# A change to a kernel

A Trainium2 kernel in raw Bass. Each change is traced through the code before it is run; then its result is given, and at the end why.

## The inputs

The reference program's inputs, by name, type and shape:

~~~text
x: float32 [6250, 256]
src: int32 [200000]
dst: int32 [200000]
edge_attr_3: float32 [200000, 3]
L0_gnn_W: float32 [256, 256]
L0_gnn_a_src: float32 [8, 32]
L0_gnn_a_dst: float32 [8, 32]
L0_gnn_edge_W: float32 [256, 3]
L0_gnn_edge_b: float32 [256]
L0_gnn_bias: float32 [256]
L0_mix_Wq: float32 [256, 256]
L0_mix_bq: float32 [256]
L0_mix_Wk: float32 [256, 256]
L0_mix_bk: float32 [256]
L0_mix_Wv: float32 [256, 256]
L0_mix_bv: float32 [256]
L0_mix_Wo: float32 [256, 256]
L0_mix_bo: float32 [256]
L0_mix_W1: float32 [256, 1024]
L0_mix_b1: float32 [1024]
L0_mix_W2: float32 [1024, 256]
L0_mix_b2: float32 [256]
L0_mix_ln1_g: float32 [256]
L0_mix_ln1_b: float32 [256]
L0_mix_ln2_g: float32 [256]
L0_mix_ln2_b: float32 [256]
L0_ffn_W1: float32 [256, 1024]
L0_ffn_b1: float32 [1024]
L0_ffn_Wg: float32 [1024, 8]
L0_ffn_bg: float32 [8]
L0_ffn_Wd: float32 [8, 1024, 256]
L0_ffn_bd: float32 [8, 256]
~~~

## The kernel

This version passes the check below. Parts that the changes do not touch are left out, as marked.

~~~python
from contextlib import ExitStack
import concourse.bass as bass
from concourse import mybir
F32 = mybir.dt.float32
BF16 = mybir.dt.bfloat16
I32 = mybir.dt.int32
I16 = mybir.dt.int16
ALU = mybir.AluOpType
ACT = mybir.ActivationFunctionType
X = mybir.AxisListType.X
ds = bass.ds
N, C, H, D, FF, NE = 6250, 256, 8, 32, 1024, 8
E = 200000
P = 125
T = N // P
# ... lines 16 to 19 left out
SE = 512
NS_USED = -(-E // SE)
NCH = 1568
NS = NCH // 4
EP = NCH * 128
ITEMS = NS_USED + T - 1
G = 4
NG = ITEMS // G
assert NG * G == ITEMS
ITP = 456
EB = 4
JE = ITEMS // EB
assert JE * EB == ITEMS
# ... lines 33 to 44 stand in the diff
GBC = 28
NT2 = (N + NE * 127) // 128
SROW = C + 4
XROW = SROW + 1
SK = 5
BIG = 1e30
# ... lines 51 to 55 left out
def wait(eng, sem, value):
    if isinstance(value, int) and value <= 0:
        return
    eng.wait_ge(sem, value)
def pipelined(eng, n, stages):
    top = max(lag for lag, _ in stages)
    def step(s):
        for lag, fn in stages:
            if not isinstance(s, int) or 0 <= s - lag < n:
                fn(s - lag)
    for s in range(top + 1):
# ... lines 67 to 71 left out
def unrolled(n, stages):
    top = max(lag for lag, _ in stages)
    for s in range(n + top):
        for lag, fn in stages:
            if 0 <= s - lag < n:
                fn(s - lag)
def build_program(nc, io):
    stack = ExitStack()
    with stack:
        def sem(name):
            return stack.enter_context(nc.semaphore(name))
        def sems(name, n=2):
            return [sem(f"{name}{i}") for i in range(n)]
        def sb(name, shape, dt=F32, at=stack):
            return at.enter_context(nc.sbuf_tensor(name, shape, dt))
        bank = [stack.enter_context(nc.psum_tensor(f"bank{i}", [128, 512], F32)) for i in range(8)]
        h_tab = nc.dram_tensor("h_tab", (N, HR), F32).ap()
        hsplit = nc.dram_tensor("hsplit", (T, P, 3 * C), BF16).ap()
        attrx = nc.dram_tensor("attrx", (24, EP), BF16).ap()
        dst16 = nc.dram_tensor("dst16", (EP,), I16).ap()
# ... lines 92 to 95 left out
        ident = sb("ident", [128, 128])
        r1 = sb("r1", [128, T * HO])
        al = sb("al", [128, NCH * H])
# ... lines 99 to 105 left out
        ew_bf = sb("ew_bf", [56, C], BF16)
# ... lines 107 to 118 left out
        consts_in, x_in, wa_in, edges_in, wkv_in = sem("consts_in"), sems("x_in", XC), sem("wa_in"), sem("edges_in"), sem("wkv_in")
        edges_ready, attr_cast = sem("edges_ready"), sem("attr_cast")
        own_step = sem("own_step")
        items_ready, edges_stored, routed_filled, fill_ready = sem("items_ready"), sem("edges_stored"), sem("routed_filled"), sem("fill_ready")
        setup_mm, setup_ev = sem("setup_mm"), sem("setup_ev")
# ... lines 124 to 165 left out
        at = [bs[0:P, 2000 + C * u:2000 + C * (u + 1)] for u in range(2)]
# ... lines 167 to 185 left out
        mem_e = ExitStack()
        dstb = [sb(f"dstb{b}", [P, SE], I16, mem_e) for b in range(EB)]
        att = [sb(f"att{b}", [56, SE], BF16, mem_e) for b in range(EB)]
        hbt = sb("hbt", [P, HT, 3, C], BF16, mem_e)
        oneh_t = [sb(f"oneh_t{q}", [P, SE], BF16, mem_e) for q in range(2)]
        enc = [sb(f"enc{q}", [128, KC, SE], at=mem_e) for q in range(2)]
        prod = [sb(f"prod{q}", [128, KC, SE], at=mem_e) for q in range(2)]
        hsel = sb("hsel", [128, G, 32], at=mem_e)
        tbase = sb("tbase", [128, T], at=mem_e)
        iota_n = sb("iota_n", [128, P], at=mem_e)
        spare = (RING - RING_B) * 4 * HR
        apad = [al[:, spare + 896 + 128 * q:spare + 1024 + 128 * q] for q in range(2)]
        pen = [al[:, spare + 1408 + 129 * q:spare + 1408 + 129 * (q + 1)] for q in range(2)]
        small = [al[:, spare + 128 * n + 32 * (n // 3):spare + 128 * (n + 1) + 32 * (n // 3)] for n in range(6)]
        dtile = [sb(f"dtile{q}", [128, 4], at=mem_e) for q in range(NDT)]
        dist = [sb(f"dist{q}", [128, 4, P], at=mem_e) for q in range(2)]
        oneh = [sb(f"oneh{q}", [128, 4, P], at=mem_e) for q in range(NM)]
        msg = [sb(f"msg{q}", [128, 4, HO], at=mem_e) for q in range(NM - 1)] + [al[:, spare + 1666:spare + 1666 + 4 * HO].rearrange("p (c w) -> p c w", c=4)]
# ... lines 204 to 212 stand in the diff
        top = sb("top", [1, H], at=mem_e)
        dl = sb("dl", [1, 2, H], at=mem_e)
        fac = sb("fac", [P, H], at=mem_e)
        mem_e.close()
        gather_mem.close()
        acc = r1[0:P, 0:T * HO].rearrange("p (t c) -> p t c", t=T)
# ... lines 219 to 222 left out
        dn = sb("dn", [P, 2, 2, H], at=mem_d)
# ... lines 224 to 247 left out
        lgs = al[:, 7296:7296 + W2T]
        lsum = al[:, 7552:7552 + NE]
        hT = al[:, 2176:2176 + JF * 256].rearrange("p (j n) -> p j n", j=JF)
        xdT = al[:, 4352:4352 + KC * 256].rearrange("p (k n) -> p k n", k=KC)
        bdr = al[:, 4864:4864 + NE * C]
        node_in = sem("node_in")
        var_ready = sem("var_ready")
        xn_ready, xT_done, xnT_ready, zeros_set = sem("xn_ready"), sem("xT_done"), sem("xnT_ready"), sem("zeros_set")
        h_mm, hs_copied, h_stored, hb_stored = sem("h_mm"), sem("hs_copied"), sems("h_stored", NHP), sems("hb_stored", NHP)
        hb1_ready, pool_step, hb_ready, kv_mm = sem("hb1_ready"), sem("pool_step"), sem("hb_ready"), sem("kv_mm")
        kv_added, k_exped, kphi_ready, kv_acc = sem("kv_added"), sem("k_exped"), sem("kphi_ready"), sem("kv_acc")
        kv_summed = sem("kv_summed")
        went_on = sem("went_on")
        idx_in, gathered, asrc_kept = sems("idx_in"), sems("gathered", NGS), sem("asrc_kept")
        tables_in, tables_made, tables_stored, dst_in = sem("tables_in"), sem("tables_made"), sem("tables_stored"), sem("dst_in")
        wb_in = sem("wb_in")
        q_ready, q_exped, qphi_ready = sem("q_ready"), sem("q_exped"), sem("qphi_ready")
        n_ready, den_step, at_ready = sem("n_ready"), sem("den_step"), sem("at_ready")
        t_ready, atT_ready, o_ready, y1_read, y1_ready = sem("t_ready"), sem("atT_ready"), sem("o_ready"), sem("y1_read"), sem("y1_ready")
        ln1_var, ln1_sd, ln_step, yn_ready = sem("ln1_var"), sem("ln1_sd"), sem("ln_step"), sem("yn_ready")
        st_ready = sem("st_ready")
        yT_done, ynT_ready, f_mm, f_relu, g_ready = sem("yT_done"), sem("ynT_ready"), sem("f_mm"), sem("f_relu"), sem("g_ready")
# ... lines 270 to 282 stand in the diff
        srow_ready, sidx_ready, scattered = sem("srow_ready"), sem("sidx_ready"), sems("scattered", SK)
        xg_in, xgn_ready, xo_ready, gT_done, gT_ready, gh_mm, gh_gelu, y_ready = sems("xg_in"), sem("xgn_ready"), sem("xo_ready"), sem("gT_done"), sem("gT_ready"), sem("gh_mm"), sem("gh_gelu"), sem("y_ready")
        og_ready, oidx_ready, out_stored = sem("og_ready"), sem("oidx_ready"), sems("out_stored")
        x_t = io["x"].rearrange("(p t) c -> p t c", p=P)
# ... lines 287 to 290 left out
        def item_regs(eng, which, first, count=4):
            top = [NS - 1, T - 1][which]
            return nc.values_load_multi_w_load_instructions(
                items[0:1, ds(which * ITP + first, count)], engines=[eng.engine], min_val=0, max_val=top,
                skip_runtime_bounds_check_because="the table is built within these bounds")[1]
# ... lines 296 to 302 left out
        attr_f = al[:, 784:784 + 4704].rearrange("p (k j) -> p k j", k=3)
        attr_b = [al[:, 5488 + 2352 * n:5488 + 2352 * (n + 1)].bitcast(BF16).rearrange("p (k j) -> p k j", k=3) for n in range(3)]
# ... lines 305 to 314 left out
        cols = "p (c i h) -> p h i c"
        A0, A1, B0, B1, B2 = 128, 256, 384, 392, 400
        @block.sync
        def _(sp):
# ... lines 319 to 334 left out
            def load_idx(g):
# ... lines 336 to 339 left out
                for i in range(G):
                    sp.dma_start(idx[g % 2][:, 4 * i:4 * i + 4], io["src_s"][ds(s[i], 1)].rearrange("s p c -> p (s c)")).then_inc(idx_in[g % 2], 16)
            def load_links(g):
                s = item_regs(sp, 0, G * g)
                wait(sp, x_dif, g - 1)
                for i in range(G):
                    for c in range(4):
                        row = 32 * c + H * i
                        sp.dma_start(pen[g % 2][row:row + H, 1:128], pen_d[ds(s[i] * SE + 128 * c + 1, 127)].partition_broadcast(H)).then_inc(links_in[g % 2], 16)
                    for a in range(2):
                        at0 = 1 + 4 * i if a == 0 else 13 - 4 * i
                        sp.dma_start(link[g % 2][32 * a:32 * a + 1, :, :, at0:at0 + 4], links[ds(s[i], 1), 2 * a:2 * a + 2]).then_inc(links_in[g % 2], 16)
# ... lines 352 to 363 left out
            sp.dma_start(links.rearrange("(p s) k h c -> p s k h c", s=4), tabx).then_inc(tables_stored, 16)
            sp.wait_ge(tables_stored, 32)
            sp.wait_ge(zeroed, CLEARS)
            for g in range(2, NG + 2):
# ... lines 368 to 374 stand in the diff
            sp.dma_start(bdr, io["bd"].rearrange("o c -> (o c)").partition_broadcast(128)).then_inc(wr_in, 16)
            sp.dma_start(bg[:, :], io["bg"]).then_inc(wr_in, 16)
            sp.dma_start(b1f[:, :], io["b1f"]).then_inc(wr_in, 16)
            sp.dma_start(routec[:, :], io["routec"]).then_inc(wr_in, 16)
            def x2_load(i):
                wait(sp, x2_step, 8 * i - 4)
                sp.dma_start(xa[:, :, :], accd_t[:, ds(2 * i, 2), :]).then_inc(xa_in, 16)
# ... lines 382 to 384 left out
            def x_load(j):
                for u in range(2):
                    wait(sp, xo_ready, 2 * j + u - 1)
                    sp.dma_start(xg[u][:, :], routed[ds((2 * j + u) * 128, 128), :]).then_inc(xg_in[u], 16)
# ... lines 389 to 392 left out
        def _(pool):
# ... lines 394 to 403 left out
            for t in range(T):
# ... lines 405 to 407 left out
                pool.tensor_tensor(hr, hr, hp[:, 1, :], ALU.subtract).then_inc(pool_step, 1)
# ... lines 409 to 418 left out
            def gather(n):
# ... lines 420 to 423 left out
                wait(pool, msg_ready, n - RING + 1)
# ... lines 425 to 432 left out
            def clear(a, value):
                pool.memset(a, value).then_inc(zeroed, 1)
                cleared[0] += 1
                pool.wait_ge(zeroed, cleared[0])
            for q in range(2):
                clear(pen[q][:, 0:129:128], 0.0)
# ... lines 439 to 445 stand in the diff
            for n in range(RING_B, RING_B + 4):
                gather(n)
# ... lines 448 to 454 stand in the diff
                pool.wait_ge(rstd_ready, 2 * i + 1)
                pool.tensor_tensor(mvr[:, :, 1], mvr[:, :, 1], half_c[0:P, 0:1].to_broadcast([P, 2]), ALU.pow).then_inc(rstd_ready, 1)
            pipelined(pool, SB, [(0, d_rstd)])
# ... lines 458 to 487 left out
        def _(act):
            act.dma_start(ident[:, :], io["ident"]).then_inc(wa_in, 16)
# ... lines 490 to 494 left out
            def a_xnT(t):
                act.wait_ge(xT_done, t + 1)
                act.activation(xnT[:, :, t * P:(t + 1) * P], bank[t % 2][:, 0:KC * P].rearrange("p (k n) -> p k n", k=KC), ACT.Copy).then_inc(xnT_ready, 1)
            def a_h(t):
# ... lines 499 to 507 left out
                act.activation(hb[p][:, u, 0, :].rearrange("p (k h d) -> p h k d", k=KC, h=H), hn.rearrange("p h (k d) -> p h k d", k=KC), ACT.Copy).then_inc(hs_copied, 1)
# ... lines 509 to 516 left out
            def attr_part(n):
                wait(act, edges_ready, n + 1 if n else 0)
                act.activation(attr_b[n], attr_f, ACT.Copy).then_inc(attr_cast, 1)
# ... lines 520 to 538 left out
            act.dma_start(iota_i[:, :], io["iota_items"].partition_broadcast(64)).then_inc(consts_in, 16)
            act.dma_start(dlast_i, io["dst_last"]).then_inc(consts_in, 16)
            for t in range(T):
                a_exp(t)
                if t == 5:
                    act.wait_ge(edges_ready, 1)
                    act.dma_start(dst16.rearrange("(p j) -> p j", p=128), dst_s).then_inc(edges_stored, 16)
# ... lines 546 to 549 left out
                if t == 17:
# ... lines 551 to 553 left out
                    for q, (part, _) in enumerate(COMBO):
                        act.dma_start(attrx[3 * q:3 * q + 3, :].rearrange("k (p j) -> p k j", p=128), attr_b[part]).then_inc(edges_stored, 16)
# ... lines 556 to 571 left out
            def b_atT(i):
                act.wait_ge(t_ready, i + 1)
                wait(act, o_ready, i)
                act.activation(atT[:, :, :, :].rearrange("p u k n -> p (u k n)"), bank[3][:, 0:4 * P], ACT.Copy).then_inc(atT_ready, 1)
# ... lines 576 to 583 left out
            def f_ynT(i):
                act.wait_ge(yT_done, i + 1)
                wait(act, f_mm, JF * i)
                act.activation(ynT.rearrange("p k n -> p (k n)"), bank[0][:, 0:KC * W2T], ACT.Copy).then_inc(ynT_ready, 1)
# ... lines 588 to 596 left out
            def f_load_x(i):
                wait(act, acc_ready, 2 * i)
                act.dma_start(xr[:, :, :], x_t[:, ds(2 * i, 2), :]).then_inc(xr_in, 16)
            def f_store(i):
                act.wait_ge(acc_ready, 2 * i + 2)
                act.dma_start(acc_t[:, ds(2 * i, 2), :], ac[:, :, :]).then_inc(acc_stored, 16)
            unrolled(SB, [(6, f_store), (5, f_load_x), (0, f_sd1), (5, f_sd2), (3, f_relu_), (2, f_ynT)])
            act.wait_ge(acc_stored, 16 * SB)
            act.wait_ge(edges_stored, 16 * (len(COMBO) + 1))
# ... lines 606 to 614 stand in the diff
                with act.If(t != before):
# ... lines 616 to 622 stand in the diff
                m.then_inc(enc_ready, 1)
# ... lines 624 to 630 stand in the diff
                act.activation(dtile[n % NDT][:, :], dst_f[:, ds(4 * s, 4)], ACT.Identity, bias=tbase[:, ds(t, 1)]).then_inc(dt_ready, 1)
            def m_oneh(n):
                q = n % 2
                act.wait_ge(dt_ready, n + 1)
                wait(act, oneh_ready, n - 1)
                for c in range(4):
# ... lines 637 to 660 stand in the diff
                return (k - lag) // G if k >= lag and (k - lag) % G == 0 and (k - lag) // G < NG else None
            act.dma_start(hsel[:, :, :].rearrange("p i c -> p (i c)"), io["hsel"]).then_inc(wb_in, 16)
            act.dma_start(tbase[:, :], io["tbase"]).then_inc(wb_in, 16)
            act.dma_start(iota_n[:, :], io["node_row"].partition_broadcast(128)).then_inc(wb_in, 16)
            load_tile(0)
            s0, t0 = item_regs(act, 0, 0, EB), item_regs(act, 1, 0, EB)
            for b in range(EB):
                load_item(b, s0[b])
# ... lines 669 to 702 stand in the diff
            def d_xT(i):
                act.wait_ge(xdt_done, i + 1)
                wait(act, dh_mm, JF * i)
                act.activation(xdT[:, :, 0:W2T], bank[0][:, 0:KC * W2T].rearrange("p (k n) -> p k n", k=KC), ACT.Copy).then_inc(xdT_ready, 1)
# ... lines 707 to 715 left out
            def d_rows(r):
                for k in range(SK):
                    wait(act, scattered[k], 16 * r)
                    act.activation(srow[k][:, :], x2[:, ds(SK * r + k, 1), 0:XROW].rearrange("p t c -> p (t c)"), ACT.Copy).then_inc(srow_ready, 1)
            pipelined(act, T // SK, [(0, d_rows)])
            def x_T(i):
                act.wait_ge(gT_done, i + 1)
                wait(act, gh_mm, JF * i)
                act.activation(xdT.rearrange("p k n -> p (k n)"), bank[0][:, :], ACT.Copy).then_inc(gT_ready, 1)
# ... lines 725 to 731 left out
        def _(pe):
# ... lines 733 to 820 left out
            def f_T(i):
                wait(pe, ynT_ready, i)
                for u in range(2):
                    pe.wait_ge(yn_ready, 2 * i + u + 1)
                    for k in range(KC):
                        m = pe.transpose(bank[0][:, k * W2T + u * P:k * W2T + (u + 1) * P], yn[u][:, k * 128:(k + 1) * 128], ident[0:P, 0:P])
# ... lines 827 to 841 left out
            unrolled(SB, [(2, f_T), (4, lambda i: f_out(i, 0))] +
                      [st for j in range(JF) for st in ([(4, lambda i, j=j: f_out(i, j + 1))] if j < JF - 1 else []) + [(3, lambda i, j=j: f_hid(i, j))]])
            pe.wait_ge(zeroed, CLEARS)
# ... lines 845 to 855 stand in the diff
                pe.wait_ge(node_in, (t & 63) * 16 + 16)
                wait(pe, prod_ready, n - 1)
# ... lines 858 to 874 stand in the diff
                for k in range(KC):
                    for c in range(4):
                        pe.matmul(bank[7][32 * c:32 * c + 32, 0:128], hsel[:, i, :], prod[n % 2][:, k, c * 128:(c + 1) * 128], start=(i == 0 and k == 0), stop=False, skip_group_check=True)
# ... lines 878 to 933 stand in the diff
                wait(pe, xdT_ready, i)
                for u in range(2):
                    pe.wait_ge(xd_ready, 2 * i + u + 1)
                    for k in range(KC):
                        m = pe.transpose(bank[0][:, k * W2T + u * P:k * W2T + (u + 1) * P], xd[u][:, k * 128:(k + 1) * 128], ident[0:P, 0:P])
# ... lines 939 to 946 left out
            def d_part(i):
                wait(pe, lgs_ready, i)
                pe.wait_ge(dh_gelu, JF * i + JF)
                for j in range(JF):
                    g = j % 4
                    m = pe.matmul(bank[3][32 * g:32 * g + 32, 0:W2T], wgt[:, j, :], hT[:, j, 0:W2T], start=(j < 4), stop=(j >= 4), skip_group_check=True)
# ... lines 953 to 991 left out
        def _(v):
            k_own = [0]
            def own(m):
                k_own[0] += 1
                m.then_inc(own_step, 1)
                v.wait_ge(own_step, k_own[0])
            def a_stats(c):
# ... lines 999 to 1008 left out
                v.scalar_tensor_tensor(xr_[:, cs], xr_[:, cs], 1.0 / C, xtmp[0][:, cs], ALU.mult, ALU.add).then_inc(var_ready, 1)
# ... lines 1010 to 1013 left out
            def a_xn(t):
                v.tensor_scalar(xt[:, t, :], xt[:, t, :], xm[:, t:t + 1], xr_[:, t:t + 1], ALU.subtract, ALU.mult).then_inc(xn_ready, 1)
# ... lines 1016 to 1087 left out
            for k in range(KC):
                v.tensor_tensor(kvr[:, k, 0:128], bank[6 + k][:, 0:128], kvm[:, 0:128], ALU.mult).then_inc(setup_ev, 1)
                v.tensor_scalar(kvr[:, k, 128:132], kvm[:, 128:132], bank[6 + k][:, 128:129], None, ALU.mult).then_inc(setup_ev, 1)
# ... lines 1091 to 1095 left out
            v.tensor_scalar(pen_s, pen_s, BIG, -BIG, ALU.mult, ALU.add).then_inc(tables_made, 1)
# ... lines 1097 to 1104 left out
            for n in range(4):
                four = tabs[:, n, :].rearrange("p (s c) -> p s c", c=4)
# ... lines 1107 to 1117 left out
            def b_at(i):
# ... lines 1119 to 1127 left out
                for u in range(2):
                    v.wait_ge(den_step, 4 * i + u + 3)
                    v.tensor_tensor(at[u][:, :].rearrange("p (k g d) -> p k g d", k=KC, d=D), num[u][:, :, 0:128].rearrange("p k (g d) -> p k g d", d=D),
                                    den[u][:, 1, :].rearrange("p (k g) -> p k g", k=KC).unsqueeze(3).to_broadcast([P, KC, 4, D]), ALU.mult).then_inc(at_ready, 1)
# ... lines 1132 to 1152 left out
            def f_norm(i):
# ... lines 1154 to 1157 left out
                for u in range(2):
                    v.wait_ge(ln_step, 8 * i + u + 1)
                    v.tensor_scalar(xv[u], xv[u], mv[u][:, 0, 0:1], sd[u][:, 0, 1:2], ALU.subtract, ALU.mult).then_inc(ln_step, 1)
                for u in range(2):
                    v.wait_ge(ln_step, 8 * i + u + 3)
                    v.tensor_tensor(xv[u], xv[u], vec[0:P, 2, :], ALU.mult).then_inc(ln_step, 1)
# ... lines 1164 to 1166 left out
                for u in range(2):
                    v.wait_ge(ln_step, 8 * i + u + 7)
                    wait(v, yT_done, i)
                    v.tensor_scalar(yn[u][:, :], xv[u], 1.0, None, ALU.mult).then_inc(yn_ready, 1)
# ... lines 1171 to 1186 left out
            def f_out(i):
# ... lines 1188 to 1190 left out
                for u in range(2):
                    v.wait_ge(ln2_step, 8 * i + u + 1)
                    v.tensor_scalar(y2[u][:, :], y2[u][:, :], mv[u][:, 1, 0:1], sd[u][:, 1, 1:2], ALU.subtract, ALU.mult).then_inc(ln2_step, 1)
                for u in range(2):
                    v.wait_ge(ln2_step, 8 * i + u + 3)
                    v.tensor_tensor(y2[u][:, :], y2[u][:, :], vec[0:P, 4, :], ALU.mult).then_inc(ln2_step, 1)
# ... lines 1197 to 1203 left out
                    v.tensor_tensor(ac[:, u, :], y2[u][:, :], xr[:, u, :], ALU.add).then_inc(acc_ready, 1)
            unrolled(SB, [(1, f_norm), (0, f_stats), (5, f_out), (4, f_res)])
            v.wait_ge(zeroed, CLEARS)
            v.wait_ge(items_ready, 1)
# ... lines 1208 to 1222 stand in the diff
            def mark(m):
                k_own[0] += 1
                m.then_inc(own_step, 1)
# ... lines 1226 to 1242 stand in the diff
                v.wait_ge(ends_read, g + 1)
                li = link[g % 2]
                flat = "p h j -> p (h j)"
# ... lines 1246 to 1271 stand in the diff
                v.wait_ge(zeroed, CLEARS + 1)
                wait(v, acc_added, G * g)
                a = acc[:, ds(t, 1), :].rearrange("p t (h e) -> p (t h) e", h=H)
                v.tensor_tensor(a, a, fac[:, :].unsqueeze(2).to_broadcast([P, H, D + 1]), ALU.mult).then_inc(acc_scaled, 1)
            def m_msg(n):
# ... lines 1277 to 1288 stand in the diff
                a = acc[:, ds(t, 1), :].rearrange("p t c -> p (t c)")
                v.tensor_tensor(a, a, bank[6][0:P, 0:HO], ALU.add).then_inc(acc_added, 1)
# ... lines 1291 to 1334 stand in the diff
                sums = acc[:, t2, :].rearrange("p t (h e) -> p t h e", h=H)
                v.tensor_scalar(dn[:, 0, :, :], sums[:, :, :, D], 1e-10, None, ALU.max).then_inc(x2_step, 1)
                v.wait_ge(x2_step, 8 * i + 1)
                v.reciprocal(dn[:, 1, :, :], dn[:, 0, :, :]).then_inc(x2_step, 1)
                v.wait_ge(x2_step, 8 * i + 2)
                v.tensor_tensor(ag[:, :, :].rearrange("p t (h d) -> p t h d", h=H), sums[:, :, :, 0:D], dn[:, 1, :, :].unsqueeze(3).to_broadcast([P, 2, H, D]), ALU.mult).then_inc(x2_step, 1)
# ... lines 1341 to 1345 left out
                for u in range(2):
                    v.bn_stats(xst2[:, u, :], x2[:, ds(2 * i + u, 1), 0:C].rearrange("p t c -> p (t c)")).then_inc(x2_step, 1)
# ... lines 1348 to 1353 left out
            def d_xn(i):
                v.wait_ge(rstd_ready, 2 * i + 2)
                wait(v, xdt_done, i)
                for u in range(2):
                    v.tensor_scalar(xd[u][:, :], x2[:, ds(2 * i + u, 1), 0:C].rearrange("p t c -> p (t c)"), mvr[:, u, 0:1], mvr[:, u, 1:2], ALU.subtract, ALU.mult).then_inc(xd_ready, 1)
                v.tensor_scalar(x2[:, ds(2 * i, 2), C:C + 2], mvr[:, :, :], 1.0, None, ALU.mult).then_inc(pack_ready, 1)
# ... lines 1360 to 1415 left out
            def x_xn(i):
                for u in range(2):
                    v.wait_ge(xg_in[u], 16 * i + 16)
                    wait(v, gT_done, i)
                    v.tensor_scalar(xgn[u][:, :], xg[u][:, 0:C], xg[u][:, C:C + 1], xg[u][:, C + 1:C + 2], ALU.subtract, ALU.mult).then_inc(xgn_ready, 1)
            def x_out(i):
                for u in range(2):
# ... lines 1423 to 1425 left out
                    v.scalar_tensor_tensor(og[u][:, :], bank[3 + u][:, 0:C], xo[u][:, C + 2:C + 3], xo[u][:, 0:C], ALU.mult, ALU.add).then_inc(og_ready, 1)
            def x_keep(i):
# ... lines 1428 to 1430 left out
                for u in range(2):
# ... lines 1432 to 1434 left out
                    v.tensor_scalar(xo[u][:, C:SROW], xg[u][:, C:SROW], 1.0, None, ALU.mult).then_inc(xo_ready, 1)
            v.wait_ge(route_ready, 1)
            pipelined(v, NT2 // 2, [(0, x_xn), (1, x_out), (0, x_keep)])
def kernel(x, src, dst, edge_attr_3, L0_gnn_W, L0_gnn_a_src, L0_gnn_a_dst, L0_gnn_edge_W, L0_gnn_edge_b, **w):
# ... lines 1439 to 1448 left out
    def cols(a):
# ... lines 1450 to 1488 left out
    data = {
# ... lines 1490 to 1506 left out
        "b1f": cols(w["L0_ffn_b1"]), "w1f": rows(w["L0_ffn_W1"]), "wgate": np.pad(rows(w["L0_ffn_Wg"]), ((0, 0), (0, 0), (0, 32 - NE))), "lsum": np.tile(np.pad(np.eye(NE, dtype=f32), ((0, 32 - NE), (0, 0))), (4, 1)),
# ... lines 1508 to 1511 left out
    data = {n: np.ascontiguousarray(a) for n, a in data.items()}
# ... lines 1513 to 1518 left out
~~~

## The check

Each version is built for the chip and then run in the instruction-level simulator with its race detector on. The run must end, and the outputs must be finite and agree with the reference within bounds. A version can fail by a data race, a semaphore race, a deadlock, NaN or inf, wrong values, a read of memory that it has not written, or a refusal by the build. The simulator fills memory that was never written with NaN and refuses most reads of bytes that still belong to an earlier tile.

## Change 1, to the kernel above

~~~diff
--- before.py
+++ after.py
@@ -33,12 +33,13 @@
 HR = 8 + H * (D + 1)
 HO = H * (D + 1)
 NM = 3
-CLEARS = 10
+CLEARS = 11
 NDT = 4
 RING = 16
 RING_B = 7
 NGS = 6
-LM = 11
+LM = 14
+STEPS = ITEMS + LM + 2
 HT = 8
 NHP = 3
 FB3 = [1, 2, 5, 6]
@@ -204,9 +205,10 @@
         link = [sb(f"link{q}", [33, 2, H, 17], at=mem_e) for q in range(2)]
         edge = sb("edge", [33, H, 17], at=mem_e)
         tot = sb("tot", [33, H, 17], at=mem_e)
-        fin = sb("fin", [33, 128], at=mem_e)
+        fin = [sb(f"fin{q}", [33, 128], at=mem_e) for q in range(2)]
         carry = sb("carry", [128, 2], at=mem_e)
-        xs, exr = small[0], small[3]
+        xs, exr = [small[0], al[:, spare + 1280:spare + 1408]], small[3]
+        smax2 = al[:, spare + 1152:spare + 1280]
         fmax, smax = al[:, spare + 128:spare + 256], al[:, spare + 288:spare + 416]
         ends = [al[:, spare + 255 + a:spare + 288 + a] for a in range(2)]
         ex4 = small[4:6]
@@ -270,13 +272,13 @@
         z_read, ln2_var, ln2_sd, ln2_step = sem("z_read"), sem("ln2_var"), sem("ln2_sd"), sem("ln2_step")
         st2_ready = sem("st2_ready")
         xr_in, acc_ready, acc_stored = sem("xr_in"), sem("acc_ready"), sem("acc_stored")
-        item_in, oneh_t_ready, d_ready, enc_ready = sems("item_in", EB // 2), sem("oneh_t_ready"), sem("d_ready"), sem("enc_ready")
-        enc_mm, prod_ready, r_ready, zeroed = sem("enc_mm"), sem("prod_ready"), sem("r_ready"), sem("zeroed")
+        item_in, oneh_t_ready, stepped, enc_ready = sems("item_in", EB), sem("oneh_t_ready"), sem("stepped"), sem("enc_ready")
+        prod_ready, zeroed = sem("prod_ready"), sem("zeroed")
         links_in = sems("links_in")
-        x_kept, x_local, ends_up, ends_read, links_made, ends_down, carry_read, x_dif, x_exp, ex_turned, ex_kept = (
-            sem("x_kept"), sem("x_local"), sem("ends_up"), sem("ends_read"), sem("links_made"), sem("ends_down"), sem("carry_read"), sem("x_dif"), sem("x_exp"), sem("ex_turned"), sem("ex_kept"))
+        x_kept, x_local, ends_read, links_made, carry_read, x_dif, x_exp, ex_kept = (
+            sem("x_kept"), sem("x_local"), sem("ends_read"), sem("links_made"), sem("carry_read"), sem("x_dif"), sem("x_exp"), sem("ex_kept"))
         dl_ready, fac_ready, acc_scaled = sem("dl_ready"), sem("fac_ready"), sem("acc_scaled")
-        dt_ready, msg_ready, oneh_ready, dist_ready, acc_added, m_used = sem("dt_ready"), sem("msg_ready"), sem("oneh_ready"), sem("dist_ready"), sem("acc_added"), sem("m_used")
+        dt_ready, msg_ready, oneh_ready, dist_ready, acc_added = sem("dt_ready"), sem("msg_ready"), sem("oneh_ready"), sem("dist_ready"), sem("acc_added")
         xa_in, x2_step, rstd_ready, pack_ready = sem("xa_in"), sem("x2_step"), sem("rstd_ready"), sem("pack_ready")
         wr_in, wd_in, xd_ready, xdt_done, xdT_ready, dh_mm, dh_gelu, lg_mm, lgs_ready, lg_sum, lg_ready = sem("wr_in"), sem("wd_in"), sem("xd_ready"), sem("xdt_done"), sem("xdT_ready"), sem("dh_mm"), sem("dh_gelu"), sem("lg_mm"), sem("lgs_ready"), sem("lg_sum"), sem("lg_ready")
         r_step, r_exp, r_mm, route_ready = sem("r_step"), sem("r_exp"), sem("r_mm"), sem("route_ready")
@@ -368,7 +370,7 @@
                 if g < NG:
                     load_idx(g)
                 load_links(g - 2)
-            sp.wait_ge(m_used, ITEMS)
+            sp.wait_ge(stepped, STEPS)
             sp.dma_start(w1f, io["w1f"]).then_inc(wr_in, 16)
             sp.dma_start(wgt, io["wgate"]).then_inc(wr_in, 16)
             sp.dma_start(lsum, io["lsum"]).then_inc(wr_in, 16)
@@ -439,7 +441,8 @@
                 clear(link[q][:, :, :, :], 0.0)
                 clear(link[q][:, 0, :, 0:1], -BIG)
             clear(tot[:, :, 16:17], -BIG)
-            clear(fin[:, :], 0.0)
+            for q in range(2):
+                clear(fin[q][:, :], 0.0)
             clear(edge[:, :, 0:1], -BIG)
             clear(al[:, spare + 256:spare + 288], 0.0)
             pool.wait_ge(tables_stored, 32)
@@ -448,7 +451,7 @@
             clear(r1[:, :], 0.0)
             for n in range(RING_B + 4, ITEMS):
                 gather(n)
-            pool.wait_ge(m_used, ITEMS)
+            pool.wait_ge(stepped, STEPS)
             def d_rstd(i):
                 pool.wait_ge(x2_step, 8 * i + 8)
                 pool.tensor_tensor(mvr[:, :, 1], mvr[:, :, 1], eps_c[0:P, 0:1].to_broadcast([P, 2]), ALU.add).then_inc(rstd_ready, 1)
@@ -606,9 +609,9 @@
             act.wait_ge(items_ready, 1)
             act.wait_ge(zeroed, CLEARS)
             def load_item(b, s):
-                act.dma_start(dstb[b][:, :], dst16[ds(s * SE, SE)].partition_broadcast(P)).then_inc(item_in[b // 2], 16)
+                act.dma_start(dstb[b][:, :], dst16[ds(s * SE, SE)].partition_broadcast(P)).then_inc(item_in[b], 16)
                 for a in range(KC):
-                    act.dma_start(att[b][32 * a:32 * a + 24, :], attrx[:, ds(s * SE, SE)]).then_inc(item_in[b // 2], 16)
+                    act.dma_start(att[b][32 * a:32 * a + 24, :], attrx[:, ds(s * SE, SE)]).then_inc(item_in[b], 16)
             def load_tile(t):
                 act.dma_start(hbt[:, ds(t & (HT - 1), 1), :, :].rearrange("p t a c -> p (t a c)"), hsplit[ds(t, 1)].rearrange("t p c -> p (t c)")).then_inc(node_in, 16)
             def next_tile(t, before):
@@ -616,7 +619,6 @@
                     act.wait_ge(node_in, (t & 63) * 16)
                     load_tile(t)
             def e_relu(n):
-                act.wait_ge(enc_mm, n + 1)
                 wait(act, prod_ready, n - 1)
                 for k in range(KC):
                     m = act.activation(enc[n % 2][:, k, :], bank[k][:, :], ACT.Relu, bias=eb[:, k:k + 1])
@@ -624,7 +626,6 @@
             def keep_asrc(n):
                 i = n % G
                 act.wait_ge(gathered[n % NGS], 64 * (n // NGS) + 64)
-                wait(act, r_ready, n - i - G)
                 act.activation(apad[(n // G) % 2].rearrange("p (c i h) -> p c i h", c=4, i=G)[:, :, i, :], slot(n)[:, :, 0:H], ACT.Copy).then_inc(asrc_kept, 1)
             def m_dt(n, s, t):
                 wait(act, dist_ready, n - NDT + 1)
@@ -637,24 +638,19 @@
                     m = act.activation(dist[q][:, c, :], iota_n[:, :], ACT.Abs, bias=dtile[n % NDT][:, c:c + 1], scale=-1.0)
                 m.then_inc(dist_ready, 1)
                 act.wait_ge(dist_ready, n + 1)
-                wait(act, m_used, n - NM + 1)
                 act.activation(oneh[n % NM][:, :, :], dist[q][:, :, :], ACT.Relu, bias=1.0, scale=-1.0).then_inc(oneh_ready, 1)
             def g_x(g):
-                act.wait_ge(r_ready, G * g + G)
-                wait(act, x_dif, g)
-                act.activation(xs[:, :], bank[7][:, 0:128], ACT.Copy).then_inc(x_kept, 1)
+                wait(act, x_dif, g - 1)
+                act.activation(xs[g % 2], bank[7][:, 0:128], ACT.Copy).then_inc(x_kept, 1)
             def g_exp(g):
                 act.wait_ge(x_dif, g + 1)
                 act.activation(exr[:, :], exr[:, :], ACT.Exp).then_inc(x_exp, 1)
             def g_keep(g):
-                act.wait_ge(ex_turned, g + 1)
                 wait(act, msg_ready, G * (g - 1))
                 wait(act, dl_ready, g)
                 act.activation(top[:, :], bank[7][0:1, B1:B1 + H], ACT.Copy)
                 act.activation(ex4[g % 2][:, :], bank[7][:, A1:A1 + 128], ACT.Copy).then_inc(ex_kept, 1)
             def g_fac(g):
-                act.wait_ge(ends_down, g + 2)
-                act.wait_ge(carry_read, min(g + 2, NG))
                 wait(act, acc_scaled, g)
                 act.activation(fac[:, :], bank[7][0:P, B2:B2 + H], ACT.Exp).then_inc(fac_ready, 1)
             def group_at(k, lag):
@@ -669,34 +665,34 @@
                 if b > 0:
                     next_tile(t0[b], t0[b - 1])
             act.wait_ge(wb_in, 16 * 12)
-            for k in range(ITEMS + LM + 2):
+            for k in range(STEPS):
+                act.wait_ge(stepped, k + 1)
+                if (g := group_at(k, 6)) is not None:
+                    g_x(g)
+                if (g := group_at(k, 13)) is not None:
+                    g_keep(g)
+                if (g := group_at(k, 15)) is not None:
+                    g_fac(g)
                 if k % EB == 0 and k < ITEMS:
                     s_next = item_regs(act, 0, k + EB - 1, EB)
                     t_next = item_regs(act, 1, k + EB - 2, EB + 1)
                 if k < ITEMS:
                     e_relu(k)
-                if (g := group_at(k, 5)) is not None:
-                    g_x(g)
-                if (g := group_at(k, 9)) is not None:
-                    g_exp(g)
-                if (g := group_at(k, 10)) is not None:
-                    g_keep(g)
                 if 0 < k < ITEMS - EB + 1:
                     b = k % EB
-                    act.wait_ge(d_ready, k)
                     load_item((b - 1) % EB, s_next[b])
                     next_tile(t_next[b + 1], t_next[b])
                 if 0 <= k - 1 < ITEMS:
                     keep_asrc(k - 1)
-                if k % G == 0 and 8 <= k < ITEMS + 8:
-                    s_dt, t_dt = item_regs(act, 0, k - 8), item_regs(act, 1, k - 8)
-                if 0 <= k - 8 < ITEMS:
-                    m_dt(k - 8, s_dt[k % G], t_dt[k % G])
-                if 0 <= k - 10 < ITEMS:
-                    m_oneh(k - 10)
-                if (g := group_at(k, 12)) is not None:
-                    g_fac(g)
-            act.wait_ge(m_used, ITEMS)
+                if k % G == 0 and 12 <= k < ITEMS + 12:
+                    s_dt, t_dt = item_regs(act, 0, k - 12), item_regs(act, 1, k - 12)
+                if 0 <= k - 12 < ITEMS:
+                    m_dt(k - 12, s_dt[k % G], t_dt[k % G])
+                if 0 <= k - 13 < ITEMS:
+                    m_oneh(k - 13)
+                if (g := group_at(k, 11)) is not None:
+                    g_exp(g)
+            act.wait_ge(stepped, STEPS)
             act.wait_ge(acc_added, ITEMS)
             act.dma_start(wd[:, :, :], io["wd"]).then_inc(wd_in, 16)
             act.wait_ge(wr_in, 16 * 7)
@@ -845,11 +841,11 @@
             pe.wait_ge(wb_in, 16 * 12)
             def e_enc(n):
                 b = n % EB
-                pe.wait_ge(item_in[b // 2], 96 * (n // EB) + 96)
+                pe.wait_ge(item_in[b], 48 * (n // EB) + 48)
                 wait(pe, enc_ready, n)
                 for k in range(KC):
-                    pe.matmul(bank[k][:, :], ew_bf[32 * k:32 * k + 24, k * 128:(k + 1) * 128], att[b][32 * k:32 * k + 24, :], start=True, stop=True)
-                pe.drain().then_inc(enc_mm, 1)
+                    m = pe.matmul(bank[k][:, :], ew_bf[32 * k:32 * k + 24, k * 128:(k + 1) * 128], att[b][32 * k:32 * k + 24, :], start=True, stop=True)
+                return m
             def e_dst(n, t):
                 q = n % 2
                 pe.wait_ge(oneh_t_ready, n + 1)
@@ -858,17 +854,17 @@
                 for k in range(KC):
                     for a in range(3):
                         pe.matmul(bank[2 + 2 * q + k][:, :], hbt[:, ds(t & (HT - 1), 1), a, k * 128:(k + 1) * 128].rearrange("p t c -> p (t c)"), oneh_t[q][:, :], start=(a == 0), stop=(a == 2))
-                pe.drain().then_inc(d_ready, 1)
             def bank7_read(k):
-                if k % G == 0:
-                    wait(pe, ends_read, min((k - 8) // G, NG - 1) + 1)
+                def readings(lag):
+                    return min((k - lag) // G, NG - 1) + 1 if k >= lag else 0
+                if k % G == 2:
+                    wait(pe, x_kept, readings(6))
                 if k % G == 1:
-                    wait(pe, carry_read, min((k - 9) // G, NG - 1) + 1)
-                    wait(pe, fac_ready, min((k - 9) // G, NG))
-                if k % G == 2:
-                    wait(pe, x_kept, min((k - 6) // G, NG - 1) + 1)
+                    wait(pe, ends_read, readings(9))
+                    wait(pe, ex_kept, readings(13))
                 if k % G == 3:
-                    wait(pe, ex_kept, min((k - 11) // G, NG - 1) + 1)
+                    wait(pe, carry_read, readings(11))
+                    wait(pe, fac_ready, readings(15))
             def e_sum(n):
                 i = n % G
                 pe.wait_ge(prod_ready, n + 1)
@@ -878,56 +874,57 @@
                 if i == G - 1:
                     pe.wait_ge(asrc_kept, n + 1)
                     pe.matmul(bank[7][:, 0:128], apad[(n // G) % 2], ident[:, :], start=False, stop=True, skip_group_check=True)
-                pe.drain().then_inc(r_ready, 1)
             def new_sums():
                 pe.matmul(bank[7][:, 0:128], ident[:, :], ident[:, :], start=True, stop=True, skip_group_check=True)
             def g_up(g):
                 pe.wait_ge(x_local, g + 1)
                 pe.matmul(bank[7][0:33, A0:A0 + 128], ends[0], ident[:, :], start=False, stop=False, skip_group_check=True)
                 pe.matmul(bank[7][0:33, A0:A0 + 128], ends[1], ident[:, ::-1], start=False, stop=False, skip_group_check=True)
-                pe.drain().then_inc(ends_up, 1)
             def g_down(g):
-                if g > 0:
-                    pe.wait_ge(dl_ready, g)
-                    pe.wait_ge(oneh_ready, G * (g - 1) + 1)
-                    pe.matmul(bank[7][0:P, B2:B2 + H], oneh[(G * (g - 1)) % NM][0:1, 0, :], dl[0:1, 1, :], start=False, stop=False, skip_group_check=True)
-                if g < NG:
-                    pe.wait_ge(links_made, g + 1)
-                    pe.matmul(bank[7][:, B0:B0 + 2], fin[:, :], ident[0:33, 0:33:32], start=False, stop=False, skip_group_check=True)
-                pe.drain().then_inc(ends_down, 1)
+                pe.wait_ge(links_made, g + 1)
+                pe.matmul(bank[7][:, B0:B0 + 2], fin[g % 2][:, :], ident[0:33, 0:33:32], start=False, stop=False, skip_group_check=True)
+            def g_spread(g):
+                pe.wait_ge(dl_ready, g + 1)
+                pe.wait_ge(oneh_ready, G * g + 1)
+                pe.matmul(bank[7][0:P, B2:B2 + H], oneh[(G * g) % NM][0:1, 0, :], dl[0:1, 1, :], start=False, stop=False, skip_group_check=True)
             def g_turn(g):
                 pe.wait_ge(x_exp, g + 1)
-                pe.matmul(bank[7][0:1, B1:B1 + H], smax[:, 0:1], ident[:, 0:H], start=False, stop=False, skip_group_check=True)
+                pe.matmul(bank[7][0:1, B1:B1 + H], smax2[:, 0:1], ident[:, 0:H], start=False, stop=False, skip_group_check=True)
                 pe.matmul(bank[7][:, A1:A1 + 128], exr[:, :], ident[:, :], start=False, stop=False, skip_group_check=True)
-                pe.drain().then_inc(ex_turned, 1)
             def m_sum(n):
                 pe.wait_ge(msg_ready, n + 1)
                 pe.wait_ge(oneh_ready, n + 1)
                 wait(pe, acc_added, n)
                 for c in range(4):
-                    pe.matmul(bank[6][0:P, 0:HO], oneh[n % NM][:, c, :], msg[n % NM][:, c, :], start=(c == 0), stop=(c == 3))
-                pe.drain().then_inc(m_used, 1)
+                    m = pe.matmul(bank[6][0:P, 0:HO], oneh[n % NM][:, c, :], msg[n % NM][:, c, :], start=(c == 0), stop=(c == 3))
+                return m
             def group_at(k, lag):
                 return (k - lag) // G if k >= lag and (k - lag) % G == 0 and (k - lag) // G < NG else None
-            for k in range(ITEMS + LM + 2):
+            e_enc(0).then_inc(stepped, 1)
+            for k in range(ITEMS + LM + 1):
                 if k % EB == 0 and k < ITEMS:
                     t = item_regs(pe, 1, k, EB)
+                if k < ITEMS:
+                    e_dst(k, t[k % EB])
+                if 0 <= k - LM - 1 and k + 1 < ITEMS:
+                    m_sum(k - LM - 1)
                 bank7_read(k)
                 if 0 <= k - 2 < ITEMS:
                     e_sum(k - 2)
-                elif k % G == 2:
+                elif k % G == 2 and k < ITEMS + LM:
                     new_sums()
                 if (g := group_at(k, 7)) is not None:
                     g_up(g)
-                if k % G == 0 and 8 <= k <= G * NG + 8:
-                    g_down((k - 8) // G)
                 if (g := group_at(k, 10)) is not None:
+                    g_down(g)
+                if (g := group_at(k, LM)) is not None:
+                    g_spread(g)
+                if (g := group_at(k, 12)) is not None:
                     g_turn(g)
-                if k < ITEMS:
-                    e_enc(k)
-                    e_dst(k, t[k % EB])
-                if 0 <= k - LM - 1 < ITEMS:
-                    m_sum(k - LM - 1)
+                if k + 1 < ITEMS:
+                    e_enc(k + 1).then_inc(stepped, 1)
+                else:
+                    m_sum(k - LM - 1).then_inc(stepped, 1)
             pe.wait_ge(wr_in, 16 * 7)
             pe.wait_ge(acc_added, ITEMS)
             def d_T(i):
@@ -1208,15 +1205,12 @@
             v.wait_ge(wb_in, 16 * 12)
             def e_onehot(n, t):
                 b = n % EB
-                v.wait_ge(item_in[b // 2], 96 * (n // EB) + 96)
-                wait(v, d_ready, n - 1)
+                v.wait_ge(item_in[b], 48 * (n // EB) + 48)
                 v.tensor_scalar(oneh_t[n % 2][:, :], dstb[b][:, :], nid[0:P, ds(t, 1)], None, ALU.is_equal).then_inc(oneh_t_ready, 1)
             def e_prod(n, k):
                 q = n % 2
                 if k == 0:
-                    v.wait_ge(d_ready, n + 1)
                     v.wait_ge(enc_ready, n + 1)
-                    wait(v, r_ready, n - 1)
                 m = v.scalar_tensor_tensor(prod[q][:, k, :], enc[q][:, k, :], adst[:, k:k + 1], bank[2 + 2 * q + k][:, :], ALU.add, ALU.mult)
                 if k == KC - 1:
                     m.then_inc(prod_ready, 1)
@@ -1226,17 +1220,15 @@
                 return k_own[0]
             def g_leaky(g):
                 v.wait_ge(x_kept, g + 1)
-                wait(v, ex_turned, g)
-                return mark(v.scalar_tensor_tensor(xs[:, :], xs[:, :], 0.2, xs[:, :], ALU.mult, ALU.max))
+                return mark(v.scalar_tensor_tensor(xs[g % 2], xs[g % 2], 0.2, xs[g % 2], ALU.mult, ALU.max))
             def g_fmax(g, known):
                 v.wait_ge(links_in[g % 2], 16 * 24 * (g // 2) + 16 * 24)
                 v.wait_ge(own_step, known)
-                return mark(v.tensor_tensor_scan(fmax[:, :], pen[g % 2][:, 0:128], xs[:, :], -BIG, ALU.add, ALU.max))
+                return mark(v.tensor_tensor_scan(fmax[:, :], pen[g % 2][:, 0:128], xs[g % 2], -BIG, ALU.add, ALU.max))
             def g_smax(g, known):
                 v.wait_ge(own_step, known)
                 v.tensor_tensor_scan(smax[:, ::-1], pen[g % 2][:, 1:129][:, ::-1], fmax[:, ::-1], -BIG, ALU.add, ALU.max).then_inc(x_local, 1)
             def g_ends(g):
-                v.wait_ge(ends_up, g + 1)
                 v.tensor_copy(edge[0:1, :, 0:1], tot[0:1, :, 16:17])
                 v.tensor_copy(edge[:, :, 1:17].rearrange("p h (i c) -> p h i c", c=4), bank[7][0:33, A0:A0 + 128].rearrange(cols, c=4, i=G)).then_inc(ends_read, 1)
             def g_chain(g):
@@ -1246,26 +1238,26 @@
                 return mark(v.tensor_tensor_scan(tot[:, :, :].rearrange(flat), li[:, 0].rearrange(flat), edge[:, :, :].rearrange(flat), -BIG, ALU.add, ALU.max))
             def g_fin(g, known):
                 v.wait_ge(own_step, known)
-                li = link[g % 2]
+                li, f = link[g % 2], fin[g % 2]
                 four = "p h (i c) -> p h i c"
-                v.tensor_tensor(fin[0:1, :].rearrange(cols, c=4, i=G), tot[0:1, :, 0:16].rearrange(four, c=4), li[0:1, 1, :, 1:17].rearrange(four, c=4), ALU.add)
-                v.tensor_tensor(fin[32:33, ::-1].rearrange(cols, c=4, i=G), tot[32:33, :, 0:16].rearrange(four, c=4), li[32:33, 1, :, 1:17].rearrange(four, c=4), ALU.add).then_inc(links_made, 1)
+                v.tensor_tensor(f[0:1, :].rearrange(cols, c=4, i=G), tot[0:1, :, 0:16].rearrange(four, c=4), li[0:1, 1, :, 1:17].rearrange(four, c=4), ALU.add)
+                v.tensor_tensor(f[32:33, ::-1].rearrange(cols, c=4, i=G), tot[32:33, :, 0:16].rearrange(four, c=4), li[32:33, 1, :, 1:17].rearrange(four, c=4), ALU.add).then_inc(links_made, 1)
             def g_carry(g):
-                v.wait_ge(ends_down, g + 1)
-                v.tensor_copy(carry[:, :], bank[7][:, B0:B0 + 2]).then_inc(carry_read, 1)
+                v.tensor_copy(carry[:, :], bank[6][:, B0:B0 + 2]).then_inc(carry_read, 1)
             def g_fmax2(g):
                 v.wait_ge(carry_read, g + 1)
-                return mark(v.tensor_tensor_scan(fmax[:, :], pen[g % 2][:, 0:128], xs[:, :], carry[:, 0:1], ALU.add, ALU.max))
+                return mark(v.tensor_tensor_scan(exr[:, :], pen[g % 2][:, 0:128], xs[g % 2], carry[:, 0:1], ALU.add, ALU.max))
             def g_smax2(g, known):
                 v.wait_ge(own_step, known)
-                own(v.tensor_tensor_scan(smax[:, ::-1], pen[g % 2][:, 1:129][:, ::-1], fmax[:, ::-1], carry[:, 1:2], ALU.add, ALU.max))
-                v.tensor_tensor(exr[:, :], xs[:, :], smax[:, :], ALU.subtract).then_inc(x_dif, 1)
+                return mark(v.tensor_tensor_scan(smax2[:, ::-1], pen[g % 2][:, 1:129][:, ::-1], exr[:, ::-1], carry[:, 1:2], ALU.add, ALU.max))
+            def g_dif(g, known):
+                v.wait_ge(own_step, known)
+                v.tensor_tensor(exr[:, :], xs[g % 2], smax2[:, :], ALU.subtract).then_inc(x_dif, 1)
             def g_delta(g):
                 v.wait_ge(ex_kept, g + 1)
-                return mark(v.tensor_tensor(dl[0:1, 0, :], fin[0:1, 0:H], top[:, :], ALU.subtract))
+                return mark(v.tensor_tensor(dl[0:1, 0, :], fin[g % 2][0:1, 0:H], top[:, :], ALU.subtract))
             def g_delta2(g, known):
                 v.wait_ge(own_step, known)
-                wait(v, ends_down, g + 1 if g else 0)
                 v.tensor_scalar(dl[0:1, 1, :], dl[0:1, 0, :], -200.0, None, ALU.max).then_inc(dl_ready, 1)
             def g_scale(g, t):
                 v.wait_ge(fac_ready, g + 1)
@@ -1277,12 +1269,10 @@
                 g, i = n // G, n % G
                 v.wait_ge(ex_kept, g + 1)
                 v.wait_ge(gathered[n % NGS], 64 * (n // NGS) + 64)
-                wait(v, m_used, n - NM + 1)
                 w = ex4[g % 2][:, :].rearrange("p (c i h) -> p c i h", c=4, i=G)[:, :, i, :]
                 v.tensor_tensor(msg[n % NM][:, :, :].rearrange("p c (h e) -> p c h e", h=H), slot(n)[:, :, 8:HR].rearrange("p c (h e) -> p c h e", h=H),
                                 w.unsqueeze(3).to_broadcast([128, 4, H, D + 1]), ALU.mult).then_inc(msg_ready, 1)
             def m_acc(n, t):
-                v.wait_ge(m_used, n + 1)
                 wait(v, acc_added, n)
                 if n % G == 0:
                     v.wait_ge(acc_scaled, n // G + 1)
@@ -1291,44 +1281,51 @@
             def group_at(k, lag):
                 return (k - lag) // G if k >= lag and (k - lag) % G == 0 and (k - lag) // G < NG else None
             e_onehot(0, item_regs(v, 1, 0)[0])
-            for k in range(ITEMS + LM + 3):
+            for k in range(STEPS):
                 if k % G == 0:
                     if k + 1 < ITEMS:
                         t_hot = item_regs(v, 1, k + 1, G)
-                    if k >= LM:
+                    if k + G > LM + 2:
                         n0 = max(0, k - LM - 2)
                         t_acc = item_regs(v, 1, n0)
-                g1, g2, g3, g4 = (group_at(k, lag) for lag in (6, 7, 8, LM))
+                g1, g2, g3, g4 = (group_at(k, lag) for lag in (6, 9, 11, 13))
+                v.wait_ge(stepped, k + 1)
                 if (g := group_at(k, LM + 2)) is not None:
                     g_scale(g, t_acc[k - LM - 2 - n0])
                 if 0 <= k - LM - 2 < ITEMS:
                     m_acc(k - LM - 2, t_acc[k - LM - 2 - n0])
-                if g4 is not None:
-                    known = g_delta(g4)
+                if g2 is not None:
+                    g_ends(g2)
+                if g3 is not None:
+                    g_carry(g3)
+                if 0 <= k - 1 < ITEMS:
+                    e_prod(k - 1, 0)
                 if g1 is not None:
                     known = g_leaky(g1)
-                if 0 <= k - 1 < ITEMS:
-                    e_prod(k - 1, 0)
-                if g4 is not None:
-                    g_delta2(g4, known)
-                if g1 is not None:
-                    known = g_fmax(g1, known)
+                if g3 is not None:
+                    known = g_fmax2(g3)
                 if 0 <= k - 1 < ITEMS:
                     e_prod(k - 1, 1)
                 if g1 is not None:
+                    known = g_fmax(g1, known)
+                if g3 is not None:
+                    known = g_smax2(g3, known)
+                if g2 is not None:
+                    known = g_chain(g2)
+                if k + 1 < ITEMS:
+                    e_onehot(k + 1, t_hot[k % G])
+                if g1 is not None:
                     g_smax(g1, known)
                 if g2 is not None:
-                    g_ends(g2)
-                    known = g_chain(g2)
                     g_fin(g2, known)
                 if g3 is not None:
-                    g_carry(g3)
-                    known = g_fmax2(g3)
-                    g_smax2(g3, known)
-                if k + 1 < ITEMS:
-                    e_onehot(k + 1, t_hot[k % G])
+                    g_dif(g3, known)
+                if g4 is not None:
+                    known = g_delta(g4)
                 if 0 <= k - LM < ITEMS:
                     m_msg(k - LM)
+                if g4 is not None:
+                    g_delta2(g4, known)
             v.wait_ge(acc_added, ITEMS)
             def d_x2(i):
                 t2 = ds(2 * i, 2)
~~~

### Trace

**Step 1. Hunks in order.**
- Constants: `CLEARS` becomes 11, `LM` 14, and `STEPS = ITEMS + LM + 2` is new.
- SBUF: `fin` becomes two buffers, `xs` becomes two (`small[0]` and `al[spare+1280:1408]`), and `smax2` is new at `al[spare+1152:1280]`.
- Semaphores: `item_in` becomes four and `stepped` is new. `d_ready`, `enc_mm`, `r_ready`, `ends_up`, `ends_down`, `ex_turned` and `m_used` go.
- SP and Pool: the tail waits use `stepped >= STEPS`, and `fin` is cleared twice.
- ACT: per-semaphore waits become `stepped >= k + 1`, and lags are 6, 13, 15, 11, 12, 13.
- PE: drains go, and the last matmul of an iteration increments `stepped`. `g_down` is split into `g_down` and `g_spread`, and `bank7_read` has new residues.
- DVE: new order, new lags 6, 9, 11, 13. `g_carry` reads `bank[6][:, B0:B0 + 2]` where it read `bank[7]`. Scans write `exr` and `smax2`.

**Step 2. Counts.** NS_USED = 391 and T = 50, so ITEMS = 440, NG = 110, STEPS = 456. Clears: pen 2, link 4, tot 1, fin 2, edge 1, al 1, making 11; `r1` is the twelfth, matching `CLEARS + 1` in `g_scale`. `stepped` gets one from `e_enc(0)` and one from each of the 455 iterations, 456 in all. ACT and DVE at k = 455 wait for 456, so the count suffices.

**Step 3. Is any message sum skipped or doubled?** For k+1 < 440, `m_sum(k - 15)` runs when k >= 15, the last being k = 438 with n = 423. From k = 439, the `else` branch does n = 424, up to k = 454 with n = 439. All 440 run once. DVE's `m_acc(k - 16)` ends at k = 455.

**Step 4. Does `stepped` mean completion?** It is attached to a matmul. The Trainium skill's TensorE page says matmuls start and complete in program order, so the increment also covers earlier matmuls. ACT or DVE at step k therefore sees PE iterations through k-1 finished.

**Step 5. Item buffers.** Each slot gets three DMAs, 48 counts, and readers wait `48 * (n // EB) + 48` on their own semaphore. At ACT step k, slot (k-1)%4 is reloaded. Its readers are `e_enc(k-1)`, `e_dst(k-1)` and `e_onehot(k-1)`. The first two precede the increment of iteration k-1, and `e_dst` waited on `oneh_t_ready >= k`, which covers the third.

**Step 6. Ring reuse without `m_used`.** ACT writes `oneh[n % 3]` at k = n+13, and `m_sum(n-3)` is in PE iteration n+12, before its increment. DVE writes `msg` at k = n+14, later still. `g_spread(g)` reads `oneh[4g % 3]` at iteration 4g+14, while the next writer of that slot comes at ACT step 4g+16 behind `stepped >= 4g+17`. Both are ordered.

**Step 7. Scratch layout.** `small` ends at spare+800, `apad` covers 896 to 1152, `smax2` 1152 to 1280, `xs[1]` 1280 to 1408, and `pen` starts at 1408. No overlap. `exr` is rewritten at DVE 4g+11; `g_turn(g-1)` read it in iteration 4g+8, which is done.

**Step 8. Bank 7 guards.** `g_x(g)` reads at ACT 4g+6, and PE iteration 4g+6 (residue 2) waits `x_kept >= g+1`. `g_ends(g)` reads at DVE 4g+9, and PE at residue 1 waits `ends_read >= g+1`. `g_keep` at 4g+13 is met by `ex_kept`, also at residue 1. `g_fac` at 4g+15 is met by `fac_ready` at residue 3. Residue 3 with lag 11 waits `carry_read`, meant for a bank 7 read at DVE 4g+11. Each guard holds PE off bank 7 only, of the iteration's matmuls ahead of `e_enc(k + 1)`, since `bank7_read` runs after `e_dst` and `m_sum`.

**Step 9. What does `g_carry` read?** The PE writes `matmul(bank[7][:, B0:B0 + 2], fin[g % 2][:, :], ...)`, with B0 = 384. DVE does `tensor_copy(carry[:, :], bank[6][:, B0:B0 + 2])`. In this loop bank 6 gets only `bank[6][0:P, 0:HO]` with HO = 264, columns 0 to 263. So columns 384 and 385 of bank 6 hold nothing that `g_down` produced, and `carry` is wrong from k = 11. Any earlier use of those columns would lie in left-out lines. If nothing wrote them, the first read at k = 11 meets NaN.

**Step 10. Is the bank 6 read ordered against `m_sum`?** At k = 15, DVE passes `stepped >= 16` (iteration 14 done) and runs `g_carry(1)`, since (15-11)/4 = 1. PE enters iteration 15. `e_dst(15)` needs `oneh_t_ready >= 16` and `prod_ready >= 14`, both raised at DVE step 14. `m_sum(0)` then needs `msg_ready >= 1` (DVE step 14), `oneh_ready >= 1` (ACT step 13) and `acc_added >= 0`, which is skipped. Nothing there waits on DVE step 15; the `carry_read` wait sits in `bank7_read`, after `m_sum`. PE therefore writes bank 6, partitions 0 to 124, with nothing ordering it against DVE's read of the same bank and quadrants. The Trainium skill's PSUM page says a TensorE write and a VectorE read on one bank and quadrant collide even at disjoint columns.

**Step 11. Does it recur?** At k = 19, `m_acc(3)` precedes `g_carry(2)` on DVE and raises `acc_added` to 4, which frees `m_sum(4)` in PE iteration 19 just as DVE reads bank 6. The overlap repeats every group until the tail.

**Step 12. Weighing.** Counts, slot reuse and bank 7 guards hold. `g_carry` reads the wrong bank. From printed lines alone, the unordered sharing of bank 6 between `m_sum(0)` and `g_carry(1)` is established at k = 15. The stale or unwritten contents would be met at k = 11, but what they hold rests on unseen lines; a NaN or an unwritten read there is the main alternative, and wrong values would follow otherwise. The forecast is a PSUM bank conflict on bank 6.

Verdict before the run: it fails with a data race (chance of passing: 3 in 100).

### Result

The version read memory that it had not written, or went out of bounds.

~~~text
RuntimeError: Attempt to read data for psum tensor bank6 (id: 7) accessed memory that's uninitialized
~~~

## Trying a fix

Step 9 found this: the uninitialized `bank6` of the message is what `g_carry` reads, columns B0 = 384 and 385, while `g_down` writes those columns of `bank[7]`. The copy must name `bank[7]`, which also removes the unordered sharing of step 10.

~~~diff
--- before.py
+++ after.py
@@ -1244,5 +1244,5 @@
                 v.tensor_tensor(f[32:33, ::-1].rearrange(cols, c=4, i=G), tot[32:33, :, 0:16].rearrange(four, c=4), li[32:33, 1, :, 1:17].rearrange(four, c=4), ALU.add).then_inc(links_made, 1)
             def g_carry(g):
-                v.tensor_copy(carry[:, :], bank[6][:, B0:B0 + 2]).then_inc(carry_read, 1)
+                v.tensor_copy(carry[:, :], bank[7][:, B0:B0 + 2]).then_inc(carry_read, 1)
             def g_fmax2(g):
                 v.wait_ge(carry_read, g + 1)
~~~

`g_down(g)` writes bank 7 in PE iteration 4g+10, and `stepped >= 4g+12` at DVE step 4g+11 covers it. In iteration 4g+11 the PE's `carry_read >= g+1` wait holds it off bank 7 until the copy ends. No count or buffer changes. The remaining risk is a fault after k = 11 that the first stop hid; the printed guards and slot reuses show none. Chance of passing: 93 in 100.

The patched version failed with a data race.

~~~text
PsumBankConflict: PSUM bank conflict (core 0): Activation READ(bank7) and the earlier DVE READ(bank7) both use PSUM bank 7, partitions 0-31, and nothing orders them: the earlier instruction is DVE instruction #1658 and engine Activation is only synchronized with DVE instructions through #1653. Two engines may not access one 2048-byte PSUM bank within the same 32-partition quadrant at the same time, reads included and whether or not their bytes overlap (here partitions 0-32 on DVE and 0-0 on Activation): the bank is one single-ported RAM per partition and the hardware does not arbitrate. On trn2 the NEFF runs to completion and NRT reports TRAINIUM_NC_ERROR_TYPE_PSUM_COLLISION (NRT_EXEC_COMPLETED_WITH_ERR, code 1004), a colliding read can return corrupted data and a colliding Activation or DVE write is mostly dropped; measured for every pairing of a PE write, an Activation read or write and a DVE read or write in one block, clean across quadrants and across banks. Order the two with a semaphore wait, or put them on different banks. (neuron-cc's scheduler fences such pairs, in a pass co
~~~

### A second try, on top of the first

The first fault is gone, and a second one that it hid now shows. In the message, DVE's partitions 0-32 are the `bank[7][0:33, ...]` copy of `g_ends`, and Activation's 0-0 are the `top` copy of `g_keep`. Their lags, 9 and 13, differ by G = 4, so from k = 13 `g_keep(g)` and `g_ends(g + 1)` share a step behind the same `stepped` count, with no wait between them. The change moved both lags. Lags 11 and 15 repeat the slip: `g_carry(g + 1)` and `g_fac(g)` share step 4g+15, and the change cut the `carry_read` wait from `g_fac`. ACT needs DVE's count first in both places. DVE reads before it needs that step's `ex_kept`, so the opposite order would cost it a wait.

~~~diff
--- before.py
+++ after.py
@@ -647,4 +647,5 @@
                 act.activation(exr[:, :], exr[:, :], ACT.Exp).then_inc(x_exp, 1)
             def g_keep(g):
+                act.wait_ge(ends_read, min(g + 2, NG))
                 wait(act, msg_ready, G * (g - 1))
                 wait(act, dl_ready, g)
@@ -652,4 +653,5 @@
                 act.activation(ex4[g % 2][:, :], bank[7][:, A1:A1 + 128], ACT.Copy).then_inc(ex_kept, 1)
             def g_fac(g):
+                act.wait_ge(carry_read, min(g + 2, NG))
                 wait(act, acc_scaled, g)
                 act.activation(fac[:, :], bank[7][0:P, B2:B2 + H], ACT.Exp).then_inc(fac_ready, 1)
~~~

Each ACT read of bank 7 now follows the DVE read of its step; reads in other steps are ordered by the `bank7_read` waits and `stepped`. A deadlock is the new risk, but `g_ends` and `g_carry` come early in the DVE step and need only `fac_ready` and `ex_kept` from earlier steps; `g_delta` follows `g_ends`. The `min` meets the last group's count. A later hidden fault remains possible. Chance of passing: 90 in 100.

The patched version passed the check.

The run shows no fault left that the check sees; it does not test the `g_fac` wait alone, and a chip did not run it. The patch cures both faults, but `e_relu` now waits behind DVE's read in those steps. "show none" was false: lags 9 and 13 meet. "that step's `ex_kept`" fits `g_keep` alone. "need only" omits `stepped`, among other counts.

## Why change 1 failed

Two rules decide, both from the messages: PSUM must be written before it is read, and two engines' reads of one bank and quadrant need an order. Before the change, `g_carry` read `bank[7]` behind `ends_down`; the PE's `ex_kept` wait held `g_up(g + 1)`, and so `g_ends(g + 1)`, behind `g_keep(g)`; `g_fac` waited on `carry_read`.

On a chip, the wrong-bank read would take whatever bank 6 held as the carry, so both scans would start from wrong values.

The trace in hindsight. Step 12 went wrong. Step 9 had the cause, "`carry` is wrong from k = 11", yet the verdict went to "a PSUM bank conflict on bank 6" at k = 15. The wrong-bank read is certain at k = 11, before the overlap at k = 15; that it would stop the run there rested on left-out lines, and the message settles it. The check lists a never-written read as a failure of its own, and step 9 spoke of NaN.

Step 8 stopped short: "Each guard holds PE off bank 7 only". ACT against DVE was not tried, so step 12's "bank 7 guards hold" is false for that pair. The second run failed on `g_keep` against `g_ends`. No run reported the pair `g_fac` and `g_carry`. Step 8's reason, that `bank7_read` runs after `m_sum`, fails from k = 439, where `m_sum` comes last; this does no harm.

Step 10's overlap is soundly counted, was not reached, and is absent from the patched version, whose `g_carry` leaves bank 6. Step 5 is wrong in one detail that does no harm: `e_dst(k-1)` does not read the item buffers `dstb` and `att`, but `hbt` and `oneh_t`; only its wait on `oneh_t_ready` matters there.

To carry over. When a change rewrites an evacuation from PSUM, match the bank and columns of each read to the write that fills them, then, for every two engines that access one bank and quadrant, reads included, find the wait that orders them. Where the mismatched columns may never have been written, the run can stop at that read, before a later overlap is met.
